# A change to a kernel

A Trainium2 kernel in Tile for eight cores. Each change is traced through the code before it is run; then its result is given, and at the end why.

## The inputs

From the reference program:

~~~python
kernel_name = 'mk_conv_preact_d2_conv_nchw256_r2_c597e8'
~~~

The reference program's inputs, by name, type and shape, before any split over the cores:

~~~text
x: bfloat16 [4, 128, 112, 112]
L0_conv_ln_gamma: bfloat16 [128]
L0_conv_ln_beta: bfloat16 [128]
L0_conv_w_qkv: bfloat16 [384, 128]
L0_conv_b_qkv: bfloat16 [384]
L0_conv_w_out: bfloat16 [128, 128]
L0_conv_b_out: bfloat16 [128]
L1_conv_Wqkv: bfloat16 [128, 384]
L1_conv_bqkv: bfloat16 [384]
L1_conv_dw_w: bfloat16 [128, 1, 3, 3]
L1_conv_dw_b: bfloat16 [128]
L1_conv_Wproj: bfloat16 [128, 128]
L1_conv_bproj: bfloat16 [128]
L1_conv_bn1_g: bfloat16 [128]
L1_conv_bn1_b: bfloat16 [128]
L1_conv_bn1_m: bfloat16 [128]
L1_conv_bn1_v: bfloat16 [128]
L1_conv_alpha1: bfloat16 [1]
L1_conv_Wfc1: bfloat16 [128, 1024]
L1_conv_bfc1: bfloat16 [1024]
L1_conv_Wfc2: bfloat16 [1024, 128]
L1_conv_bfc2: bfloat16 [128]
L1_conv_bn2_g: bfloat16 [128]
L1_conv_bn2_b: bfloat16 [128]
L1_conv_bn2_m: bfloat16 [128]
L1_conv_bn2_v: bfloat16 [128]
L1_conv_alpha2: bfloat16 [1]
~~~

## The kernel

This version passes the check below.

~~~python
from concourse import bass, mybir
from concourse.libnrt import PhysicalAddress, get_dma_mask_from_physical, logical_to_physical_core_id
from concourse.kernels.custom_comms.operand import DstId, remote_transfer
from concourse.masks import make_identity
F32 = mybir.dt.float32
BF = mybir.dt.bfloat16
ALU = mybir.AluOpType
AF = mybir.ActivationFunctionType
NT = 6272
WR = 896
def input_shard_spec():
    return {"x": (("core_a", "core_b"), None, "hbm", None)}
def chip_phys(arm):
    lg0 = arm.logical - arm.logical % 8
    return [logical_to_physical_core_id(lg, arm.node_id_4 & 1, trn_type="TRN2") for lg in range(lg0, lg0 + 8)]
def kernel(tc, ins, outs):
    nc = tc.nc
    x, out = ins["x"], outs[0]
    lpc = nc.allow_low_precision(reason="bf16 storage, fp32 accumulation")
    lpc.__enter__()
    V, A, P_, T = nc.vector, nc.scalar, nc.gpsimd, nc.tensor
    def mm(o, l, r, start=True, stop=True, tp=None):
        if tp is None:
            T.matmul(o, l, r, start=start, stop=stop)
        else:
            T.matmul(o, l, r, start=start, stop=stop, tile_position=tp)
    def exchange(dst, src):
        with tc.collective(replica_groups=[list(range(8))], shared_outs=[dst], sems=1) as cc:
            (recv,) = cc.sems
            inc = cc.remote_dma_broadcast_einops(dst, src, remote_sem=recv, repeat="R p f -> S p R f")
            cc.wait_inc(recv, inc, acquire=[dst])
    pid = V.partition_id()
    half = pid % 2
    pbase = (pid // 2) * 2
    pid_pe = T.partition_id()
    pbase_pe = (pid_pe // 2) * 2
    itop = nc.s_assert_within(8 + half * (pid - 9), 0, 8)
    ibot = nc.s_assert_within(pid + 1 + half * (7 - pid), 0, 8)
    with tc.sbuf_pool(name="const", bufs=1) as cp:
        rows = cp.tile([23, 128], BF, name="rows")
        rows0 = cp.tile([5, 128], BF, name="rows0")
        wpr = cp.tile([128, 128], BF, name="wpr")
        x1 = cp.tile([128, NT], BF, name="x1")
        t1 = cp.tile([128, NT], BF, name="t1")
        wq = cp.tile([128, 3, 128], BF, name="wq")
        wo = cp.tile([128, 128], BF, name="wo")
        W1 = cp.tile([128, 384], BF, name="W1")
        Wf1 = cp.tile([128, 1024], BF, name="Wf1")
        Wf2 = cp.tile([128, 8, 128], BF, name="Wf2")
        WP = cp.tile([128, 4, 128], BF, name="WP")
        dwb = cp.tile([128, 32, 9], BF, name="dwb")
        al = cp.tile([128, 2], BF, name="al")
        brow = cp.tile([128, 256], BF, name="brow")
        ident = cp.tile([128, 128], BF, name="ident")
        ones = cp.tile([128, 128], BF, name="ones")
        onesm = cp.tile([128, 1], BF, name="onesm")
        bones = cp.tile([128, 128], F32, name="bones")
        m01 = cp.tile([128, 2], F32, name="m01")
        ind = cp.tile([128, 2], BF, name="ind")
        mask16 = cp.tile([128, 32], F32, name="mask16")
        sm = cp.tile([128, 32], F32, name="sm")
        sm0 = cp.tile([128, 5], F32, name="sm0")
        epsc = cp.tile([128, 1], F32, name="epsc")
        negC = cp.tile([128, 1], F32, name="negC")
        WqT = cp.tile([128, 384], BF, name="WqT")
        Wc = cp.tile([128, 384], BF, name="Wc")
        woT = cp.tile([128, 128], BF, name="woT")
        svec = cp.tile([128, 16], F32, name="svec")
        smb = cp.tile([128, 8], BF, name="smb")
        st1 = cp.tile([128, 2], F32, name="st1")
        e1 = cp.tile([128, 8, 2], F32, name="e1")
        st2 = cp.tile([128, 2], F32, name="st2")
        e2 = cp.tile([128, 8, 2], F32, name="e2")
        bst = cp.tile([128, 14, 6], F32, name="bst")
        bst2 = cp.tile([128, 14, 6], F32, name="bst2")
        vecs = [("L0_conv_ln_gamma", 1), ("L0_conv_ln_beta", 1), ("L0_conv_b_qkv", 3), ("L0_conv_b_out", 1),
                ("L1_conv_bqkv", 3), ("L1_conv_dw_b", 1), ("L1_conv_bproj", 1), ("L1_conv_bn1_g", 1),
                ("L1_conv_bn1_b", 1), ("L1_conv_bn1_m", 1), ("L1_conv_bn1_v", 1), ("L1_conv_bfc1", 8),
                ("L1_conv_bfc2", 1), ("L1_conv_bn2_g", 1), ("L1_conv_bn2_b", 1), ("L1_conv_bn2_m", 1),
                ("L1_conv_bn2_v", 1)]
        col = {}
        off = 0
        for n, k in vecs:
            col[n] = off
            off += k
        def C(n, k=0):
            n = ("L0_conv_" if n in ("ln_gamma", "ln_beta", "b_qkv", "b_out") else "L1_conv_") + n
            return (sm0 if col[n] < 5 else sm)[:, col[n] + k:col[n] + k + 1]
        with tc.sbuf_pool(name="l0", bufs=1) as lp, tc.psum_pool(name="ps0", bufs=1) as pp:
            xs = lp.tile([128, NT], BF, name="xs")
            xf = x.rearrange("b c h w -> (b c) (h w)")
            make_identity(nc, ident[:])
            A.dma_start(out=wq[:], in_=ins["L0_conv_w_qkv"].rearrange("(j p) c -> p j c", p=128))
            for i, (n, k) in enumerate(vecs[:3]):
                A.dma_start(out=rows0[col[n]:col[n] + k, :], in_=ins[n].rearrange("(k p) -> k p", k=k))
            A.preload_act_table_set("natural_log_exp_and_others")
            for k in range(7):
                nc.sync.dma_start(out=xs[:, k * WR:(k + 1) * WR], in_=xf[:, k * WR:(k + 1) * WR])
            nc.sync.dma_start(out=rows[0:1, :], in_=ins["L0_conv_b_out"].rearrange("(k p) -> k p", k=1))
            nc.sync.dma_start(out=wo[:], in_=ins["L0_conv_w_out"][:, :])
            for i, (n, k) in enumerate(vecs):
                if i >= 4:
                    nc.sync.dma_start(out=rows[col[n] - 5:col[n] - 5 + k, :], in_=ins[n].rearrange("(k p) -> k p", k=k))
            nc.sync.dma_start(out=W1[:], in_=ins["L1_conv_Wqkv"][:, :])
            nc.sync.dma_start(out=al[:, 0:1], in_=ins["L1_conv_alpha1"].rearrange("(o a) -> o a", o=1).to_broadcast([128, 1]))
            nc.sync.dma_start(out=al[:, 1:2], in_=ins["L1_conv_alpha2"].rearrange("(o a) -> o a", o=1).to_broadcast([128, 1]))
            nc.sync.dma_start(out=brow[:], in_=ins["L1_conv_bqkv"].rearrange("(o n) -> o n", o=1)[:, 128:384].to_broadcast([128, 256]))
            nc.sync.dma_start(out=wpr[:], in_=ins["L1_conv_Wproj"][:, :])
            nc.sync.dma_start(out=Wf1[:], in_=ins["L1_conv_Wfc1"][:, :])
            nc.sync.dma_start(out=Wf2[:], in_=ins["L1_conv_Wfc2"].rearrange("(m p) o -> p m o", p=128))
            for s in range(4):
                nc.sync.dma_start(out=WP[32 * s:32 * s + 32], in_=ins["L1_conv_Wproj"].rearrange("(i e) o -> e i o", e=32))
                nc.sync.dma_start(out=dwb[32 * s:32 * s + 32].rearrange("p e t -> p (e t)"),
                                  in_=ins["L1_conv_dw_w"][32 * s:32 * s + 32].rearrange("e o a b -> o (e a b)").to_broadcast([32, 288]))
            NV = 2
            Vb = [lp.tile([128, 14, 4, 32], BF, name=f"Vb{i}") for i in range(NV)]
            idf = lp.tile([128, 128], F32, name="idf")
            cent = lp.tile([128, 128], F32, name="cent")
            P_.tensor_copy(idf[:], ident[:])
            P_.tensor_scalar(cent[:], ident[:], -1.0 / 128, None, op0=ALU.add)
            for i in range(NV):
                P_.memset(Vb[i][:], 0.0)
            V.memset(onesm[:], 1.0 / 128)
            V.memset(epsc[:], 1e-5)
            V.memset(negC[:], 0.0)
            V.memset(ind[:], 0.0)
            V.memset(ind[0:64, 0:1], 1.0)
            V.memset(ind[64:128, 1:2], 1.0)
            def masks():
                V.memset(ones[:], 1.0)
                b4 = lp.tile([128, 32], F32, name="b4")
                V.reduce_sum(b4[:], idf[:].rearrange("p (g k) -> p g k", k=4), axis=mybir.AxisListType.X)
                b16 = lp.tile([128, 8], F32, name="b16")
                V.reduce_sum(b16[:], idf[:].rearrange("p (g k) -> p g k", k=16), axis=mybir.AxisListType.X)
                V.tensor_scalar(b4[:], b4[:], 0.125, None, op0=ALU.mult)
                V.reduce_sum(m01[:], b16[:].rearrange("p (j t) -> p t j", t=2), axis=mybir.AxisListType.X)
                V.tensor_copy(bones[:].rearrange("p (g k) -> p g k", k=4), b4[:].rearrange("p (g o) -> p g o", o=1).to_broadcast([128, 32, 4]))
                V.tensor_scalar(mask16[:].rearrange("p (t k) -> p t k", t=2), m01[:].rearrange("p (t o) -> p t o", o=1).to_broadcast([128, 2, 16]), 0.25, None, op0=ALU.mult)
            def pa(nm="a"):
                return pp.tile([128, 512], F32, name=nm, tag="a", bufs=4)
            ps = pa()
            mm(ps[:, 0:5], rows0[:], ident[0:5, 0:5])
            A.activation(sm0[:], ps[:, 0:5], AF.Copy)
            ps = pa()
            for j in range(3):
                mm(ps[:, 128 * j:128 * j + 128], wq[:, j, :], ident[:])
            Wg = lp.tile([128, 384], F32, name="Wg")
            A.activation(Wg[:], ps[:, 0:384], AF.Copy, scale=C("ln_gamma"))
            A.activation(WqT[:], ps[:, 0:384], AF.Copy)
            ps = pa()
            mm(ps[:, 0:384], cent[:], Wg[:])
            A.activation(Wc[:, 0:128], ps[:, 0:128], AF.Copy, scale=0.25)
            A.activation(Wc[:, 128:256], ps[:, 128:256], AF.Copy)
            WvP = lp.tile([128, 2, 4, 16], BF, name="WvP")
            A.activation(WvP[:].rearrange("c p j d -> c j p d"), ps[:, 256:384].rearrange("c (j p d) -> c j p d", j=4, p=2), AF.Copy)
            P_.tensor_copy(smb[:, 0:1], C("ln_beta"))
            psq = pa()
            mm(psq[:, 0:1], WqT[:, 0:128], smb[:, 0:1])
            mm(psq[:, 1:2], WqT[:, 256:384], smb[:, 0:1])
            APC = [5, 8, 11]
            DPC = [i for i in range(14) if i not in APC]
            NA, ND = len(APC), len(DPC)
            asum = lp.tile([128, 2, NA], F32, name="asum")
            junk = lp.tile([128, 2 * NA, 448], BF, name="junk")
            for n, i in enumerate(DPC):
                V.bn_stats(bst[:, n, :], xs[:, 448 * i:448 * i + 448])
            for n, i in enumerate(APC):
                sl = slice(448 * i, 448 * i + 448)
                A.activation(junk[:, 2 * n, :], xs[:, sl], AF.Identity, accum_out=asum[:, 0, n:n + 1])
                A.activation(junk[:, 2 * n + 1, :], xs[:, sl], AF.Square, accum_out=asum[:, 1, n:n + 1])
            mv1 = lp.tile([128, 6], F32, name="mv1")
            V.bn_aggr(mv1[:, 0:2], bst[:, 0:ND, :])
            V.reduce_sum(mv1[:, 4:6], asum[:], axis=mybir.AxisListType.X)
            V.scalar_tensor_tensor(mv1[:, 1:2], mv1[:, 0:1], mv1[:, 0:1], mv1[:, 1:2], op0=ALU.mult, op1=ALU.add)
            V.tensor_scalar(mv1[:, 2:4], mv1[:, 0:2], ND / 14.0, None, op0=ALU.mult)
            V.scalar_tensor_tensor(st1[:], mv1[:, 4:6], 1.0 / NT, mv1[:, 2:4], op0=ALU.mult, op1=ALU.add)
            masks()
            bq = svec[:, 0:1]
            V.tensor_scalar(bq, psq[:, 0:1], C("b_qkv", 0), 0.25, op0=ALU.add, op1=ALU.mult)
            V.tensor_scalar(smb[:, 1:2], psq[:, 1:2], C("b_qkv", 2), None, op0=ALU.add)
            def warm(n, r):
                ps = pa()
                for _ in range(n):
                    mm(ps[:, 0:448], ident[:], r)
            warm(5, junk[:, 2 * NA - 1, :])
            bo = svec[:, 1:2]
            a1, a2, x1a, x1b, c2 = (svec[:, 6:7], svec[:, 7:8], svec[:, 8:9], svec[:, 9:10], svec[:, 10:11])
            bq1, bk1 = svec[:, 11:12], svec[:, 12:13]
            cs = cp.tile([128, 8], F32, name="cs")
            alf = lp.tile([128, 2], F32, name="alf")
            def late_prep():
                ps = pa()
                mm(ps[:, 0:23], rows[:], ident[0:23, 0:23])
                V.tensor_copy(sm[:, 5:28], ps[:, 0:23])
                ps = pa()
                mm(ps[:, 0:128], wo[:], ident[:])
                A.activation(woT[:], ps[:, 0:128], AF.Copy)
                ps = pa()
                mm(ps[:, 0:1], woT[:], smb[:, 1:2])
                V.tensor_scalar(bo, ps[:, 0:1], C("b_out"), None, op0=ALU.add)
            def l1_prep(stage):
                if stage == 0:
                    P_.tensor_copy(alf[:], al[:])
                    P_.tensor_copy(smb[:, 3:4], C("dw_b"))
                    for n, bn in enumerate(("bn1", "bn2")):
                        P_.tensor_copy(cs[:, n:n + 1], C(bn + "_v"))
                    A.activation(cs[:, 0:2], cs[:, 0:2], AF.Ln, bias=epsc[:])
                elif stage == 1:
                    A.activation(cs[:, 0:2], cs[:, 0:2], AF.Exp, scale=-0.5)
                    for n, (bn, a_) in enumerate((("bn1", a1), ("bn2", a2))):
                        P_.tensor_tensor(cs[:, 2:3], cs[:, n:n + 1], C(bn + "_g"), op=ALU.mult)
                        P_.tensor_tensor(a_, cs[:, 2:3], alf[:, n:n + 1], op=ALU.add)
                        P_.tensor_tensor(cs[:, 3:4], cs[:, 2:3], C(bn + "_m"), op=ALU.mult)
                        P_.tensor_tensor(cs[:, 4 + n:5 + n], C(bn + "_b"), cs[:, 3:4], op=ALU.subtract)
                else:
                    ps = pa()
                    mm(ps[:, 0:1], wpr[:], smb[:, 3:4])
                    V.tensor_tensor(cs[:, 7:8], ps[:, 0:1], C("bproj"), op=ALU.add)
                    V.scalar_tensor_tensor(c2, C("bfc2"), a2, cs[:, 5:6], op0=ALU.mult, op1=ALU.add)
            def gn_scale(e, s_ap, nb_ap, tag):
                w = lp.tile([128, 8], F32, name="gnw" + tag)
                p = pa()
                for i in range(2):
                    mm(p[:, 0:2], bones[:], e[:, bass.ds(pbase_pe + i, 1), :].rearrange("p a f -> p (a f)"), start=(i == 0), stop=(i == 1))
                V.tensor_copy(w[:, 2:4], p[:, 0:2])
                V.scalar_tensor_tensor(w[:, 4:5], w[:, 2:3], w[:, 2:3], w[:, 3:4], op0=ALU.mult, op1=ALU.subtract)
                V.tensor_scalar(w[:, 4:5], w[:, 4:5], -1.0, 0.0, op0=ALU.mult, op1=ALU.max)
                A.activation(w[:, 5:6], w[:, 4:5], AF.Ln, bias=epsc[:])
                A.activation(s_ap, w[:, 5:6], AF.Exp, scale=-0.5)
                V.scalar_tensor_tensor(nb_ap, w[:, 2:3], -1.0, s_ap, op0=ALU.mult, op1=ALU.mult)
            def stats_out(bs, st, tag):
                mv = lp.tile([128, 2], F32, name="mv" + tag)
                V.bn_aggr(mv[:], bs[:])
                V.tensor_copy(st[:, 0:1], mv[:, 0:1])
                V.scalar_tensor_tensor(st[:, 1:2], mv[:, 0:1], mv[:, 0:1], mv[:, 1:2], op0=ALU.mult, op1=ALU.add)
            exchange(e1[:], st1[:])
            s1, o1 = svec[:, 2:3], svec[:, 3:4]
            gn_scale(e1, s1, o1, "1")
            st = [dict() for _ in range(7)]
            GR = [(0, 8), (8, 6)]
            def tl(k, nm, shape, bufs, dt=BF):
                st[k][nm] = lp.tile(shape, dt, name=nm, tag=nm, bufs=bufs)
                return st[k][nm]
            def A1(k):
                g = tl(k, "g", [128, WR], 3)
                sq = tl(k, "sq", [128, WR], 2)
                (V if k < 1 else P_).tensor_scalar(g[:], xs[:, k * WR:(k + 1) * WR], s1, o1, op0=ALU.mult, op1=ALU.add)
                (V if k < 1 else P_).tensor_tensor(sq[:], g[:], g[:], op=ALU.mult)
            def A2(k):
                g, sq = st[k]["g"], st[k]["sq"]
                ps = pa()
                for c in range(7):
                    mm(ps[:, c:c + 1], g[:, 128 * c:128 * c + 128], onesm[:])
                for c in range(7):
                    mm(ps[:, 8 + c:9 + c], sq[:, 128 * c:128 * c + 128], onesm[:])
                ln = tl(k, "ln", [128, 3, 16], 2, F32)
                A.activation(ln[:, 0, :].rearrange("p (a b) -> p a b", a=2)[:, :, 0:7],
                             ps[:, 0:16].rearrange("p (a b) -> p a b", a=2)[:, :, 0:7], AF.Copy)
                E = V if k == 0 else P_
                E.tensor_tensor(ln[:, 1, 0:7], ln[:, 0, 0:7], ln[:, 0, 0:7], op=ALU.mult)
                E.tensor_tensor(ln[:, 1, 0:7], ln[:, 0, 8:15], ln[:, 1, 0:7], op=ALU.subtract)
                E.tensor_scalar(ln[:, 1, 0:7], ln[:, 1, 0:7], 0.0, None, op0=ALU.max)
            def A2b(k):
                ln = st[k]["ln"]
                rs = tl(k, "rs", [128, 8], 2)
                A.activation(ln[:, 2, 0:7], ln[:, 1, 0:7], AF.Ln, bias=epsc[:])
                A.activation(rs[:, 0:7], ln[:, 2, 0:7], AF.Exp, scale=-0.5)
            def spread(ps, lo, col):
                t = lo
                while t < lo + 448:
                    c = t // 128
                    e = min(lo + 448, 128 * c + 128)
                    mm(ps[:, t - lo:e - lo], col(c), ident[:, t - 128 * c:e - 128 * c])
                    t = e
            def A3(k):
                g, rs = st[k]["g"], st[k]["rs"]
                xn = tl(k, "xn", [128, WR], 2)
                xnv = xn[:].rearrange("p (w r c) -> p r w c", r=8, c=8)
                for hh in range(2):
                    ps = pa()
                    lo = 448 * hh
                    spread(ps, lo, lambda c: rs[:, c:c + 1].to_broadcast([128, 128]))
                    V.tensor_tensor(xnv[:, 4 * hh:4 * hh + 4], g[:, lo:lo + 448].rearrange("p (r w c) -> p r w c", r=4, c=8),
                                    ps[:, 0:448].rearrange("p (r w c) -> p r w c", r=4, c=8), op=ALU.mult)
            def KK(k, hh):
                w0, nw = GR[hh]
                lo, n = 64 * w0, 64 * nw
                xn = st[k]["xn"]
                if hh == 0:
                    tl(k, "Q", [128, WR], 2)
                    tl(k, "Km", [128, 14, 2, 64], 2)
                Km = st[k]["Km"]
                ps = pa()
                mm(ps[:, 0:n], Wc[:, 128:256], xn[:, lo:lo + n])
                ks = lp.tile([128, 512], BF, name="ks", tag="ks", bufs=2)
                A.activation(ks[:, 0:n], ps[:, 0:n], AF.Copy)
                kv = ks[:, 0:n].rearrange("p (w t) -> p w t", t=64)
                V.tensor_scalar(Km[:, w0:w0 + nw, 0, :], kv, m01[:, 0:1], None, op0=ALU.mult)
                V.tensor_scalar(Km[:, w0:w0 + nw, 1, :], kv, m01[:, 1:2], None, op0=ALU.mult)
            def QQ(k, hh):
                w0, nw = GR[hh]
                lo, n = 64 * w0, 64 * nw
                xn, Q = st[k]["xn"], st[k]["Q"]
                ps = pa()
                mm(ps[:, 0:n], Wc[:, 0:128], xn[:, lo:lo + n])
                A.activation(Q[:, lo:lo + n], ps[:, 0:n], AF.Identity, bias=bq)
            def VV(k, hh):
                w0, nw = GR[hh]
                lo, n = 64 * w0, 64 * nw
                xn = st[k]["xn"]
                vb = Vb[k % NV]
                ps = pa()
                for w in range(nw):
                    for p in range(2):
                        mm(ps[64 * p:64 * p + 64, 64 * w:64 * w + 64], xn[:, lo + 64 * w:lo + 64 * w + 64],
                           WvP[:, p].rearrange("c j d -> c (j d)"), tp=(0, 64 * p))
                vc = lp.tile([128, 512], BF, name="vc", tag="vc", bufs=2)
                V.tensor_copy(vc[:, 0:n], ps[:, 0:n])
                vcv = vc[:, 0:n].rearrange("p (w j d) -> p w j d", j=4, d=16)
                P_.tensor_copy(vb[0:64, w0:w0 + nw, :, 0:16], vcv[0:64])
                P_.tensor_copy(vb[64:128, w0:w0 + nw, :, 16:32], vcv[64:128])
            def SS(k, hh, jj):
                w0, nw = GR[hh]
                Q, Km = st[k]["Q"], st[k]["Km"]
                sp = st[k]["sp%d%d" % (hh, jj)] = pp.tile([128, 2, 512], F32, name="s", tag="s", bufs=2)
                for w in range(nw):
                    for j2 in range(2):
                        j = 2 * jj + j2
                        mm(sp[:, j2, 64 * w:64 * w + 64], Km[32 * j:32 * j + 32, w0 + w].rearrange("p a t -> p (a t)"),
                           Q[32 * j:32 * j + 32, 64 * (w0 + w):64 * (w0 + w) + 64], tp=(32 * j, 0))
            def EE(k, hh, jj):
                n = 64 * GR[hh][1]
                if jj == 0:
                    st[k]["P%d" % hh] = lp.tile([128, 4, n], BF, name="P%d" % hh, tag="P%d" % hh, bufs=2)
                Ph, sp = st[k]["P%d" % hh], st[k]["sp%d%d" % (hh, jj)]
                A.activation(Ph[:, 2 * jj:2 * jj + 2, :], sp[:, :, 0:n], AF.Exp, bias=negC[:])
            def PV(k, hh):
                w0, nw = GR[hh]
                lo, n = 64 * w0, 64 * nw
                Ph, vb = st[k]["P%d" % hh], Vb[k % NV]
                if hh == 0:
                    tl(k, "osb", [128, WR], 2)
                po = pa()
                for w in range(nw):
                    for j in range(4):
                        mm(po[32 * j:32 * j + 32, 64 * w:64 * w + 64], vb[:, w0 + w, j, :], Ph[:, j, 64 * w:64 * w + 64], tp=(0, 32 * j))
                A.activation(st[k]["osb"][:, lo:lo + n], po[:, 0:n], AF.Copy)
            def ZZ(k):
                zp = pa()
                for hh in range(2):
                    w0, nw = GR[hh]
                    Ph = st[k]["P%d" % hh]
                    for pr in range(nw // 2):
                        for j in range(4):
                            c = 8 * (w0 // 2 + pr) + 2 * j
                            mm(zp[:, c:c + 2], Ph[:, j, 128 * pr:128 * pr + 128], ind[:])
                rz = tl(k, "rz", [128, 56], 2)
                V.reciprocal(rz[:], zp[:, 0:56])
                rzx = tl(k, "rzx", [128, 7, 128], 2)
                (V if k == 6 else P_).tensor_copy(rzx[:].rearrange("p a (h d) -> p (a h) d", d=16), rz[:].rearrange("p (h o) -> p h o", o=1).to_broadcast([128, 56, 16]))
            def NO(k):
                rzx, o_sb = st[k]["rzx"], st[k]["osb"]
                on = tl(k, "on", [128, WR], 2)
                for hh in range(2):
                    lo = 448 * hh
                    ps = pa()
                    spread(ps, lo, lambda c: rzx[:, c, :])
                    V.tensor_tensor(on[:, lo:lo + 448], o_sb[:, lo:lo + 448], ps[:, 0:448], op=ALU.mult)
            def PR(k, hh):
                onv = st[k]["on"][:].rearrange("p (w r c) -> p r w c", r=8, c=8)
                for _ in range(1):
                    lo = k * WR + 448 * hh
                    ps = pa()
                    mm(ps[:, 0:448], woT[:], onv[:, 4 * hh:4 * hh + 4])
                    V.scalar_tensor_tensor(x1[:, lo:lo + 448], ps[:, 0:448], bo, xs[:, lo:lo + 448], op0=ALU.add, op1=ALU.add)
                    V.bn_stats(bst2[:, 2 * k + hh, :], x1[:, lo:lo + 448])
            def do(f, k, *a):
                if 0 <= k < 7:
                    f(k, *a)
            msch = tc.manual_schedule(engines={mybir.EngineType.PE, mybir.EngineType.Activation, mybir.EngineType.DVE})
            for t in range(-3, 7):
                if t == 1:
                    msch.__enter__()
                if t == 0:
                    SS(0, 0, 0)
                do(SS, t, 0, 1)
                do(EE, t, 0, 0)
                do(A1, t + 3)
                do(KK, t + 1, 0)
                do(PV, t - 1, 1)
                do(A2, t + 2)
                do(PR, t - 2, 0)
                do(SS, t, 1, 0)
                do(EE, t, 0, 1)
                do(QQ, t + 1, 0)
                do(ZZ, t - 1)
                do(VV, t + 1, 0)
                do(PR, t - 2, 1)
                if t == -2:
                    warm(3, st[0]["sq"][:, 0:448])
                do(SS, t, 1, 1)
                do(EE, t, 1, 0)
                do(KK, t + 1, 1)
                do(PV, t, 0)
                do(NO, t - 1)
                do(A2b, t + 2)
                if t in (2, 3, 4):
                    l1_prep(t - 2)
                if t >= 0:
                    do(SS, t + 1, 0, 0)
                do(EE, t, 1, 1)
                do(A3, t + 2)
                do(QQ, t + 1, 1)
                do(VV, t + 1, 1)
                if t == -3:
                    late_prep()
            PV(6, 1)
            ZZ(6)
            PR(5, 0)
            PR(5, 1)
            NO(6)
            PR(6, 0)
            PR(6, 1)
            msch.__exit__(None, None, None)
            stats_out(bst2, st2, "2")
            exchange(e2[:], st2[:])
            s2, o2 = svec[:, 4:5], svec[:, 5:6]
            gn_scale(e2, s2, o2, "2")
        l1ctx = tc.sbuf_pool(name="l1", bufs=1)
        lp = l1ctx.__enter__()
        with tc.psum_pool(name="ps1", bufs=1) as pp:
            W1s = lp.tile([128, 384], BF, name="W1s")
            V.tensor_scalar(W1s[:], W1[:], s2, None, op0=ALU.mult)
            V.tensor_copy(smb[:, 2:3], o2)
            V.tensor_scalar(smb[:, 4:5], st2[:, 0:1], float(NT), None, op0=ALU.mult)
            ps = pp.tile([128, 512], F32, name="k", tag="m", bufs=1)
            mm(ps[:, 384:385], W1[:, 0:128], smb[:, 2:3])
            mm(ps[:, 385:386], W1[:, 128:256], smb[:, 2:3])
            mm(ps[:, 0:256], smb[:, 2:3].to_broadcast([128, 128]), W1[:, 128:384])
            mm(ps[:, 256:384], smb[:, 4:5].to_broadcast([128, 128]), W1s[:, 256:384])
            V.tensor_tensor(bq1, ps[:, 384:385], C("bqkv", 0), op=ALU.add)
            nbk = lp.tile([128, 128], BF, name="nbk")
            bvr = lp.tile([128, 128], F32, name="bvr")
            svr = lp.tile([128, 128], F32, name="svr")
            V.scalar_tensor_tensor(nbk[:], ps[:, 0:128], -1.0, brow[:, 0:128], op0=ALU.mult, op1=ALU.subtract)
            V.tensor_tensor(smb[:, 5:6], ps[:, 385:386], C("bqkv", 1), op=ALU.add)
            gl = lp.tile([128, 1], BF, name="gl")
            A.activation(gl[:], s2, AF.Gelu)
            def l1_late():
                V.tensor_copy(bk1, smb[:, 5:6])
                V.tensor_tensor(bvr[:], ps[:, 128:256], brow[:, 128:256], op=ALU.add)
                V.tensor_copy(svr[:], ps[:, 256:384])
                V.tensor_tensor(cs[:, 6:7], cs[:, 7:8], o2, op=ALU.add)
                V.scalar_tensor_tensor(x1b, cs[:, 6:7], a1, cs[:, 4:5], op0=ALU.mult, op1=ALU.add)
                V.tensor_tensor(x1a, a1, s2, op=ALU.mult)
            qp = lp.tile([128, 58, 114], BF, name="qp")
            P_.memset(qp[:, :, 0:1], 0.0)
            P_.memset(qp[:, :, 113:114], 0.0)
            pay = lp.tile([128, 256], BF, name="pay")
            e3 = lp.tile([128, 9, 256], BF, name="e3")
            P_.memset(e3[:, 8, :], 0.0)
            pctx = pp.tile([128, 132], F32, name="ctx", tag="ctx", bufs=1)
            vvt = [lp.tile([128, 4, 130], BF, name=f"vv{i}") for i in range(3)]
            for i in range(3):
                P_.memset(vvt[i][:, :, 128:130], 1.0)
            def qproj(t):
                ps = pp.tile([128, 512], F32, name="q", tag="q", bufs=2)
                mm(ps[:, 0:448], W1s[:, 0:128], x1[:, 448 * t:448 * t + 448])
                dst = qp[:, 1 + 4 * t:5 + 4 * t, 1:113]
                src = ps[:, 0:448].rearrange("p (r c) -> p r c", c=112)
                if t % 3 == 2:
                    V.tensor_scalar(dst, src, bq1, 0.0, op0=ALU.add, op1=ALU.max)
                else:
                    A.activation(dst, src, AF.Relu, bias=bq1)
            qproj(0)
            qproj(13)
            P_.tensor_copy(pay[:, 32:144], qp[:, 1, 1:113])
            P_.tensor_copy(pay[:, 144:256], qp[:, 56, 1:113])
            for gidx in range(13):
                cks = list(range(4 * gidx, min(49, 4 * gidx + 4)))
                n = len(cks)
                pk = pp.tile([128, 4, 128], F32, name="pk", tag="pk", bufs=2)
                pv = pp.tile([128, 4, 128], F32, name="pv", tag="pv", bufs=2)
                for i, c in enumerate(cks):
                    mm(pk[:, i, :], x1[:, 128 * c:128 * c + 128], W1s[:, 128:256])
                    mm(pv[:, i, :], x1[:, 128 * c:128 * c + 128], W1s[:, 256:384])
                kk = lp.tile([128, 4, 128], BF, name="kk", tag="kk", bufs=3)
                vv = vvt[gidx % 3]
                V.tensor_tensor(kk[:, 0:n, :], pk[:, 0:n, :], nbk[:].rearrange("p (o d) -> p o d", o=1).to_broadcast([128, n, 128]), op=ALU.max)
                A.activation(vv[:, 0:n, 0:128], pv[:, 0:n, :], AF.Copy)
                for i, c in enumerate(cks):
                    mm(pctx[:, 0:129], kk[:, i, :], vv[:, i, 0:129], start=(c == 0), stop=(c == 48))
            l1_late()
            cw = lp.tile([128, 130], F32, name="cw")
            V.scalar_tensor_tensor(cw[:, 128:129], bk1, float(NT), pctx[:, 128:129], op0=ALU.mult, op1=ALU.add)
            V.scalar_tensor_tensor(cw[:, 0:128], svr[:], bk1, pctx[:, 0:128], op0=ALU.mult, op1=ALU.add)
            V.scalar_tensor_tensor(cw[:, 0:128], bvr[:], cw[:, 128:129], cw[:, 0:128], op0=ALU.mult, op1=ALU.add)
            for i in range(4):
                sl = slice(32 * i, 32 * i + 32)
                V.tensor_tensor(pay[sl, 0:32], cw[sl, sl], mask16[sl, :], op=ALU.mult)
            exchange(e3[:, 0:8, :], pay[:])
            for t in range(1, 13):
                qproj(t)
            V.tensor_copy(qp[:, 0, 1:113], e3[:, bass.ds(itop, 1), 144:256].rearrange("p a n -> p (a n)"))
            V.tensor_copy(qp[:, 57, 1:113], e3[:, bass.ds(ibot, 1), 32:144].rearrange("p a n -> p (a n)"))
            cx = lp.tile([128, 32], F32, name="cx")
            V.tensor_tensor(cx[:], e3[:, bass.ds(pbase, 1), 0:32].rearrange("p a n -> p (a n)"),
                            e3[:, bass.ds(pbase + 1, 1), 0:32].rearrange("p a n -> p (a n)"), op=ALU.add)
            Wt = lp.tile([128, 9, 32], BF, name="Wt")
            V.tensor_tensor(Wt[:], dwb[:].rearrange("p e t -> p t e"), cx[:].rearrange("p (o e) -> p o e", o=1).to_broadcast([128, 9, 32]), op=ALU.mult)
            xsc = lp.tile([128, NT], BF, name="xsc")
            for k in range(7):
                P_.tensor_scalar(xsc[:, k * WR:(k + 1) * WR], x1[:, k * WR:(k + 1) * WR], x1a, x1b, op0=ALU.mult, op1=ALU.add)
        with tc.psum_pool(name="ps2", bufs=1) as pp:
            ims = {}
            def bank():
                return pp.tile([128, 512], F32, name="c", tag="c", bufs=8)
            def conv(u):
                ns = 4 if u < 3 else 2
                pc = [bank() for _ in range(4)]
                for tap in range(9):
                    dy, dx = tap // 3, tap % 3
                    for i in range(4):
                        for s in range(ns):
                            r0 = 16 * u + 4 * s + dy
                            mm(pc[i][32 * s:32 * s + 32, 0:448], Wt[32 * i:32 * i + 32, tap, :],
                               qp[32 * i:32 * i + 32, r0:r0 + 4, dx:dx + 112], start=(tap == 0), stop=(tap == 8), tp=(32 * i, 32 * s))
                ims[u] = [lp.tile([128, 448], BF, name=f"im{i}", tag=f"im{i}", bufs=2) for i in range(4)]
                n = 32 * ns
                for i in range(4):
                    if i % 2 == 0:
                        A.activation(ims[u][i][0:n], pc[i][0:n, 0:448], AF.Copy)
                    else:
                        V.tensor_copy(ims[u][i][0:n], pc[i][0:n, 0:448])
            def proj(u):
                ns = 4 if u < 3 else 2
                im = ims[u]
                pr = [bank() for _ in range(ns)]
                for i in range(4):
                    for s in range(ns):
                        mm(pr[s][:, 0:448], WP[32 * s:32 * s + 32, i, :], im[i][32 * s:32 * s + 32, :], start=(i == 0), stop=(i == 3), tp=(32 * s, 0))
                for s in range(ns):
                    sl = slice(1792 * u + 448 * s, 1792 * u + 448 * s + 448)
                    if s == 3:
                        tm = lp.tile([128, 448], BF, name="tm", tag="tm", bufs=2)
                        A.activation(tm[:], pr[s][:, 0:448], AF.Copy, scale=a1)
                        P_.tensor_tensor(t1[:, sl], tm[:], xsc[:, sl], op=ALU.add)
                    else:
                        V.scalar_tensor_tensor(t1[:, sl], pr[s][:, 0:448], a1, xsc[:, sl], op0=ALU.mult, op1=ALU.add)
            wps = bank()
            for _ in range(8):
                mm(wps[:, 0:448], ident[:], qp[:, 9:13, 1:113])
            conv(0)
            for u in range(1, 4):
                conv(u)
                proj(u - 1)
            proj(3)
        l1ctx.__exit__(None, None, None)
        ffn_phase(tc, nc, mm, x1, t1, Wf1, Wf2, C, a2, c2, out)
def ffn_phase(tc, nc, mm, x1, t1, Wf1, Wf2, C, a2, c2, out):
    V, A = nc.vector, nc.scalar
    NCH = 7
    CW = NT // NCH
    with tc.sbuf_pool(name="ffn", bufs=1) as fp, tc.psum_pool(name="ps3", bufs=1) as pp:
        ys = [fp.tile([128, CW], BF, name=f"y{k}") for k in range(NCH)]
        rv = [fp.tile([128, 8, CW], BF, name=f"rv{k}") for k in range(NCH)]
        of = out.rearrange("b c (s h) w -> c b s (h w)", s=2)
        with tc.collective(replica_groups=[list(range(8))], shared_outs=[r[:] for r in rv], sems=NCH) as cc:
            for k in range(NCH):
                lo = CW * k
                h = fp.tile([128, 8, CW], BF, name="h", tag="h", bufs=2)
                r = fp.tile([128, CW], BF, name="r", tag="r", bufs=2)
                nc.gpsimd.tensor_scalar(x1[:, lo:lo + CW], x1[:, lo:lo + CW], c2, None, op0=ALU.add)
                V.scalar_tensor_tensor(r[:], t1[:, lo:lo + CW], a2, x1[:, lo:lo + CW], op0=ALU.mult, op1=ALU.add)
                for m in range(8):
                    ps = pp.tile([128, 2, 512], F32, name="f1", tag="f1", bufs=3)
                    for s in range(2):
                        mm(ps[:, s, 0:448], Wf1[:, 128 * m:128 * m + 128], t1[:, lo + 448 * s:lo + 448 * s + 448])
                    A.activation(h[:, m, :].rearrange("p (s n) -> p s n", s=2), ps[:, :, 0:448], AF.Gelu, bias=C("bfc1", m))
                for s in range(2):
                    p2 = pp.tile([128, 512], F32, name="f2", tag="f2", bufs=2)
                    for m in range(8):
                        mm(p2[:, 0:448], Wf2[:, m, :], h[:, m, 448 * s:448 * s + 448], start=(m == 0), stop=(m == 7))
                    V.scalar_tensor_tensor(ys[k][:, 448 * s:448 * s + 448], p2[:, 0:448], a2, r[:, 448 * s:448 * s + 448], op0=ALU.mult, op1=ALU.add)
            for arm in tc.SwitchCoreId([mybir.EngineType.Pool, mybir.EngineType.SP], n=128):
                phys_of = chip_phys(arm)
                me = arm.logical % 8
                pa = PhysicalAddress.from_phys(phys_of[0])
                mask = get_dma_mask_from_physical(arm.pa.phys, phys_of[0])
                for k in range(NCH):
                    cc.remote_dma_fused([remote_transfer(dst_ids=[DstId(rid=pa.rid, pnc=pa.pnc)], dma_engine_mask=mask,
                                                         remote_sem=cc.sems[k].sem, src=ys[k][:], dst=rv[k][:, me])])
                if me == 0:
                    tot = sum(bin(get_dma_mask_from_physical(p, phys_of[0])).count("1") for p in phys_of)
                    for k in range(NCH):
                        cc.wait_inc(cc.sems[k], tot, acquire=[rv[k][:]])
                        for b in range(4):
                            nc.sync.dma_start(out=of[:, b, :, k * CW:(k + 1) * CW], in_=rv[k][:, 2 * b:2 * b + 2, :])
~~~

## The check

Each version is built for the chip and then run in the instruction-level simulator with its race detector on. The run must end, and the outputs must be finite and agree with the reference within bounds. A version can fail by a data race, a semaphore race, a deadlock, NaN or inf, wrong values, a read of memory that it has not written, or a refusal by the build. The simulator fills memory that was never written with NaN and refuses most reads of bytes that still belong to an earlier tile. Tile gives a tile its slot at its first write; tiles of one tag take their slots in the order in which the code first writes them, while other ready work may be reordered; a deadlock over slots is found when the kernel is built.

## Change 1, to the kernel above

~~~diff
--- before.py
+++ after.py
@@ -7,6 +7,8 @@
 ALU = mybir.AluOpType
 AF = mybir.ActivationFunctionType
 NT = 6272
+SMAX = 78.0
+ZLO = 1e5
 WR = 896
 def input_shard_spec():
     return {"x": (("core_a", "core_b"), None, "hbm", None)}
@@ -122,15 +124,18 @@
                 P_.memset(Vb[i][:], 0.0)
             V.memset(onesm[:], 1.0 / 128)
             V.memset(epsc[:], 1e-5)
-            V.memset(negC[:], 0.0)
+            onef = lp.tile([1, 128], F32, name="onef")
+            V.memset(onef[:], 1.0)
+            rzm = lp.tile([128, 56], BF, name="rzm")
             V.memset(ind[:], 0.0)
             V.memset(ind[0:64, 0:1], 1.0)
             V.memset(ind[64:128, 1:2], 1.0)
+            b16 = lp.tile([128, 8], F32, name="b16")
+            B16 = lp.tile([128, 128], F32, name="B16")
             def masks():
                 V.memset(ones[:], 1.0)
                 b4 = lp.tile([128, 32], F32, name="b4")
                 V.reduce_sum(b4[:], idf[:].rearrange("p (g k) -> p g k", k=4), axis=mybir.AxisListType.X)
-                b16 = lp.tile([128, 8], F32, name="b16")
                 V.reduce_sum(b16[:], idf[:].rearrange("p (g k) -> p g k", k=16), axis=mybir.AxisListType.X)
                 V.tensor_scalar(b4[:], b4[:], 0.125, None, op0=ALU.mult)
                 V.reduce_sum(m01[:], b16[:].rearrange("p (j t) -> p t j", t=2), axis=mybir.AxisListType.X)
@@ -188,6 +193,45 @@
             bq1, bk1 = svec[:, 11:12], svec[:, 12:13]
             cs = cp.tile([128, 8], F32, name="cs")
             alf = lp.tile([128, 2], F32, name="alf")
+            def shift_bound():
+                P_.tensor_copy(B16[:].rearrange("p (g k) -> p g k", k=16), b16[:].rearrange("p (g o) -> p g o", o=1).to_broadcast([128, 8, 16]))
+                bw = lp.tile([128, 12], F32, name="bw")
+                G = lp.tile([128, 2, 128], BF, name="G")
+                T1 = lp.tile([128, 256], BF, name="T1")
+                T2 = lp.tile([128, 128], F32, name="T2")
+                P_.tensor_copy(smb[:, 6:7], bq)
+                ps = pa()
+                for i in range(2):
+                    mm(ps[:, 128 * i:128 * i + 128], Wc[:, 128 * i:128 * i + 128], Wc[:, 128 * i:128 * i + 128])
+                for i in range(2):
+                    V.tensor_tensor(G[:, i, :], ps[:, 128 * i:128 * i + 128], B16[:], op=ALU.mult)
+                ps = pa()
+                mm(ps[:, 0:128], G[:, 1, :], G[:, 0, :])
+                mm(ps[:, 128:256], G[:, 0, :], G[:, 1, :])
+                V.tensor_copy(T1[:], ps[:, 0:256])
+                ps = pa()
+                mm(ps[:, 0:128], T1[:, 128:256], T1[:, 0:128])
+                mm(ps[:, 128:256], T1[:, 0:128], T1[:, 128:256])
+                mm(ps[:, 256:257], G[:, 1, :], smb[:, 6:7])
+                V.tensor_copy(T2[:], ps[:, 128:256])
+                V.tensor_tensor(bw[:, 1:2], ps[:, 256:257], bq, op=ALU.mult)
+                V.tensor_tensor(T2[:], ps[:, 0:128], T2[:], op=ALU.mult)
+                V.reduce_sum(bw[:, 0:1], T2[:], axis=mybir.AxisListType.X)
+                ps = pa()
+                mm(ps[:, 0:2], B16[:], bw[:, 0:2])
+                V.tensor_scalar(bw[:, 2:4], ps[:, 0:2], 1e-30, None, op0=ALU.max)
+                A.activation(bw[:, 4:6], bw[:, 2:4], AF.Ln)
+                A.activation(bw[:, 6:7], bw[:, 4:5], AF.Exp, scale=0.125)
+                A.activation(bw[:, 7:8], bw[:, 5:6], AF.Exp, scale=0.5)
+                V.tensor_scalar(bw[:, 8:9], bw[:, 6:7], 128.0, None, op0=ALU.mult)
+                V.scalar_tensor_tensor(bw[:, 8:9], bw[:, 7:8], 128.0 ** 0.5, bw[:, 8:9], op0=ALU.mult, op1=ALU.add)
+                ps = pa()
+                mm(ps[0:1, 0:128], bw[:, 8:9], idf[:])
+                V.reduce_max(bw[0:1, 9:10], ps[0:1, 0:128], axis=mybir.AxisListType.X)
+                ps = pa()
+                mm(ps[:, 0:1], onef[:], bw[0:1, 9:10])
+                V.tensor_scalar(bw[:, 10:11], ps[:, 0:1], -1.02, SMAX, op0=ALU.mult, op1=ALU.add)
+                V.tensor_scalar(negC[:], bw[:, 10:11], 0.0, None, op0=ALU.min)
             def late_prep():
                 ps = pa()
                 mm(ps[:, 0:23], rows[:], ident[0:23, 0:23])
@@ -355,7 +399,13 @@
                             c = 8 * (w0 // 2 + pr) + 2 * j
                             mm(zp[:, c:c + 2], Ph[:, j, 128 * pr:128 * pr + 128], ind[:])
                 rz = tl(k, "rz", [128, 56], 2)
-                V.reciprocal(rz[:], zp[:, 0:56])
+                zc = tl(k, "zc", [128, 56], 2, F32)
+                V.tensor_scalar(zc[:], zp[:, 0:56], 1e-30, None, op0=ALU.max)
+                V.reciprocal(rz[:], zc[:])
+                if k == 0:
+                    P_.tensor_copy(rzm[:], rz[:])
+                else:
+                    P_.tensor_tensor(rzm[:], rzm[:], rz[:], op=ALU.max)
                 rzx = tl(k, "rzx", [128, 7, 128], 2)
                 (V if k == 6 else P_).tensor_copy(rzx[:].rearrange("p a (h d) -> p (a h) d", d=16), rz[:].rearrange("p (h o) -> p h o", o=1).to_broadcast([128, 56, 16]))
             def NO(k):
@@ -414,6 +464,7 @@
                 do(VV, t + 1, 1)
                 if t == -3:
                     late_prep()
+                    shift_bound()
             PV(6, 1)
             ZZ(6)
             PR(5, 0)
@@ -422,6 +473,56 @@
             PR(6, 0)
             PR(6, 1)
             msch.__exit__(None, None, None)
+            def true_max(k, hh):
+                w0, nw = GR[hh]
+                n = 64 * nw
+                Q, Km = st[k]["Q"], st[k]["Km"]
+                Ph = st[k]["P%d" % hh] = lp.tile([128, 4, n], BF, name="P%d" % hh, tag="P%d" % hh, bufs=2)
+                for pr in range(nw // 2):
+                    for jj in range(2):
+                        sp = pp.tile([128, 2, 512], F32, name="s", tag="s", bufs=2)
+                        for j2 in range(2):
+                            j = 2 * jj + j2
+                            for w2 in range(2):
+                                w = w0 + 2 * pr + w2
+                                mm(sp[64 * w2:64 * w2 + 64, j2, 0:128], Q[32 * j:32 * j + 32, 64 * w:64 * w + 64],
+                                   Km[32 * j:32 * j + 32, w].rearrange("p a t -> p (a t)"), tp=(32 * j, 64 * w2))
+                        sv = sp[:, :, 0:128].rearrange("p a (b t) -> p a b t", t=64)
+                        mx = lp.tile([128, 2, 2], F32, name="mx", tag="mx", bufs=2)
+                        sd = lp.tile([128, 2, 2, 64], F32, name="sd", tag="sd", bufs=2)
+                        se = lp.tile([128, 2, 128], BF, name="se", tag="se", bufs=2)
+                        V.reduce_max(mx[:], sv, axis=mybir.AxisListType.X)
+                        for j2 in range(2):
+                            V.tensor_tensor(sd[:, j2], sv[:, j2], mx[:, j2].rearrange("p (b o) -> p b o", o=1).to_broadcast([128, 2, 64]), op=ALU.subtract)
+                        A.activation(se[:], sd[:].rearrange("p a b t -> p a (b t)"), AF.Exp)
+                        ps = pa()
+                        for j2 in range(2):
+                            mm(ps[:, 128 * j2:128 * j2 + 128], se[:, j2, :], ident[:])
+                        V.tensor_copy(Ph[:, 2 * jj:2 * jj + 2, 128 * pr:128 * pr + 128], ps[:, 0:256].rearrange("p (a q) -> p a q", a=2))
+            fl = lp.tile([128, 2], F32, name="fl")
+            fi = lp.tile([1, 1], mybir.dt.int32, name="fi")
+            V.reduce_max(fl[:, 0:1], rzm[:], axis=mybir.AxisListType.X)
+            ps = pa()
+            mm(ps[0:1, 0:128], fl[:, 0:1], idf[:])
+            V.reduce_max(fl[0:1, 1:2], ps[0:1, 0:128], axis=mybir.AxisListType.X)
+            V.tensor_scalar(fi[:], fl[0:1, 1:2], 1.0 / ZLO, None, op0=ALU.is_gt)
+            bad = nc.values_load(fi[0:1, 0:1], min_val=0, max_val=1)
+            with tc.If(bad != 0):
+                for k in range(7):
+                    A1(k)
+                    A2(k)
+                    A2b(k)
+                    A3(k)
+                    for hh in range(2):
+                        KK(k, hh)
+                        QQ(k, hh)
+                        VV(k, hh)
+                        true_max(k, hh)
+                        PV(k, hh)
+                    ZZ(k)
+                    NO(k)
+                    for hh in range(2):
+                        PR(k, hh)
             stats_out(bst2, st2, "2")
             exchange(e2[:], st2[:])
             s2, o2 = svec[:, 4:5], svec[:, 5:6]
~~~

### Trace

1. The diff, hunk by hunk.
 - Constants `SMAX = 78.0` and `ZLO = 1e5`.
 - `V.memset(negC[:], 0.0)` goes. `onef` [1,128] F32 and `rzm` [128,56] BF arrive. `b16` moves out of `masks()`, and `B16` [128,128] F32 is new.
 - `shift_bound()`: tiles `bw`, `G`, `T1`, `T2`, column 6 of `smb`, PSUM tag `a`; its last line writes `negC`.
 - `ZZ`: new `zc` (two slots), clamp, reciprocal from `zc`, running maximum in `rzm` on GpSimd.
 - The call of `shift_bound()` after `late_prep()` at t = -3.
 - `true_max`, a flag `fi`, `values_load`, and `tc.If` that redoes all seven blocks.

2. Who writes `negC` before its first read? The only reader is `EE`, `bias=negC[:]`, first called at t = 0. The writer is `V.tensor_scalar(negC[:], bw[:, 10:11], 0.0, None, op0=ALU.min)`, issued at t = -3. All 128 partitions of `bw[:, 10:11]` come from `ps[:, 0:1]`, the product of `onef` [1,128] and `bw[0:1, 9:10]`, so K = 1 and M = 128. Tile tracks the cross-engine dependency. Closed.

3. The other inputs of `shift_bound`. `b16` is reduced in `masks()`, called before the loop; `bq` is written after `masks()`; `Wc[:, 0:256]` is written by two activations. In `smb`, columns 0 to 5 are used elsewhere, and 6 is free. `bw` columns in order: 0 and 1 from VectorE, 2:4 from the clamp, 4:6 from Ln, 6 and 7 from Exp, 8 from two operations, 9 only in partition 0 and read only there, 10 last. No column is read early.

4. Operand rules. `V.tensor_tensor(T2[:], ps[:, 0:128], T2[:])` has one PSUM input, because `ps[:, 128:256]` was copied to `T2` first. The Trainium skill (PSUM) says that a VectorE instruction may take at most one tensor input from PSUM; this line, `G`'s line and `bw[:, 1:2]` each take one. GpSimd touches only `B16`, `b16`, `bq`, `smb`, `rzm`, `rz`, all in SBUF. Matmul pairs match in dtype: `Wc` with `Wc`, `G` with `smb` in BF, `B16` with `bw`, `bw` with `idf`, `onef` with `bw` in F32.

5. Do the values make sense? `G` holds the two Gram matrices masked to heads of 16. The two products combine to the trace of a fourth power, summed per head by `B16`; `0.125` takes the eighth root. The bound is 128 times that plus the bias term, and `negC = min(0, 78 - 1.02*bound)`. For a moderate bound `negC` is 0, the old value. Even a shifted case divides out in Z. The clamp at 1e-30 keeps Ln finite.

6. Slots of tag `a` at t = -3. `gn_scale` for `e1` takes its tile earlier in code and waits for the exchange. The tiles of `late_prep` and `shift_bound` come after it; the exchange needs only `st1`, which uses none of them. Each new `ps` is read before the next `pa()` plus three, so four slots suffice. No cycle.

7. `ZZ`. `zp[:, 0:56]` is fully written: pairs 0 to 6, j 0 to 3, two columns each, 56. At k = 0 `rzm` is copied, at k = 1 to 6 maximised, each needing that block's `rz`. In manual scheduling VectorE sees the clamp then the reciprocal, in the order of their data. The GpSimd update is not an input of `rzx`. Closed.

8. Is the `If` taken? The flag is `max(rz) > 1e-5`, that is, some Z below 1e5. With `negC` = 0 and scores near zero Z is near 64, so rz is near 0.0156 and the flag is 1. The slow path is therefore likely to run, and must be right.

9. `true_max`, first trip k=0, hh=0, pr=0, jj=0. For j2 = 0, 1 and w2 = 0, 1 the output is `sp[64*w2:64*w2+64, j2, 0:128]`: 64 queries by 128 (head parity, key). Could different row tiles meet in one bank? `sp` is [128,2,512] F32, two banks, and j = 2*jj + j2, so row tile 32*j goes to bank j2 alone. Both w2 share the row tile and lie in different quadrants, so each start clears only its own. K = 32 at partition 32*j and M = 64 at 64*w2 match `tp=(32 * j, 64 * w2)`. The 32-row by 64-column shape is new here; the Trainium skill speaks of 32-aligned row and column groups whose position follows the operands' start partitions, and this does.

10. The data layout. `mx` is [128,2,2] over 64 keys, `sd` subtracts it, and `se` is at most 1. The matmul with `ident` transposes to partition (parity, key), column 64*w2 + query, stored in `Ph[:, j, 128*pr + ...]`. `SS` gave the same layout: partition (a t), column 64*w + query. For hh=1, w0 = 8 and three pairs fill columns 0 to 383, the whole n = 384. A middle trip, pr = 2 in hh = 0, fills 256 to 383. The row shift is common to all keys of one head and query, so `ZZ` cancels it; each Z is at least about 1.

11. The rest of the branch. `A1` to `A3` rebuild `g`, `sq`, `rs`, `xn`; `KK` creates `Q` and `Km` at hh = 0; `VV` fills `Vb[k % 2]`, whose zero halves stay; `PV` makes `osb`; `PR` rewrites all of `x1` and `bst2`, from `xs`, which is unchanged. So a second pass does not accumulate. Tags: `P0` and `P1` have two slots each and `PV` and `ZZ` release them per k; `mx`, `sd`, `se` are consumed at once. Tags `a` and `s` remain 4 + 2*2 = 8 banks.

12. Flag and control. `fl[:, 0:1]` covers 128 partitions, its transpose row is reduced in partition 0, `fi` is written as int32 0 or 1 and loaded after. `st2` is formed from `bst2` after the `If`, with no collective inside the branch. Each core may decide alone without leaving peers waiting. Added space is a few KiB beside large free room.

13. Forecast. No write is missing and no cycle appears. The riskiest new access is the set of matmuls into `sp` from several row tiles, closed by `sp[64 * w2:64 * w2 + 64, j2, 0:128]`, which gives each row tile its own bank. What remains is the build's view of the 32 by 64 tile and of the large `If`; nothing printed speaks against either. A pass is expected.

Verdict before the run: it passes the check (chance of passing: 75 in 100).

### Result

The version was refused by the build.

~~~text
AssertionError: tensor_tensor on nc.gpsimd: max with in0 dt.bfloat16, in1 dt.bfloat16 and out dt.bfloat16 has no Pool-engine datapath: with a floating-point out the Pool engine runs only pow, or add, subtract and mult on floating-point inputs (neuron-cc: NCC_IBIR766 "the Pool engine only supports pow/add/subtract/mult for float TensorTensor", or NCC_IXCG966 / NCC_IXCG083 when in0 is a 32- or 64-bit integer); use nc.vector.tensor_tensor
~~~

## Trying a fix

The message refuses a GpSimd `tensor_tensor` whose op is max and whose two inputs and output are bfloat16: with a floating-point output the Pool engine runs only pow, add, subtract and mult. The only printed line that matches is the one the change added in `ZZ`, `P_.tensor_tensor(rzm[:], rzm[:], rz[:], op=ALU.max)`; `rzm` and `rz` are both BF. Block 0 takes the copy branch, so the refused call is first built for k = 1. Step 4 checked only that these operands lie in SBUF. The running maximum has to stay, on an engine with this operation, and the message names `nc.vector.tensor_tensor`. The other printed GpSimd `tensor_tensor` calls use mult, add or subtract, and `true_max` reduces on VectorE, so no other line needs mending.

~~~diff
--- before.py
+++ after.py
@@ -406,5 +406,5 @@
                     P_.tensor_copy(rzm[:], rz[:])
                 else:
-                    P_.tensor_tensor(rzm[:], rzm[:], rz[:], op=ALU.max)
+                    V.tensor_tensor(rzm[:], rzm[:], rz[:], op=ALU.max)
                 rzx = tl(k, "rzx", [128, 7, 128], 2)
                 (V if k == 6 else P_).tensor_copy(rzx[:].rearrange("p a (h d) -> p (a h) d", d=16), rz[:].rearrange("p (h o) -> p h o", o=1).to_broadcast([128, 56, 16]))
~~~

VectorE accepts the maximum, and both inputs start at partition 0. In the manual order it follows the reciprocal that writes `rz`; at k = 1 it also waits for the GpSimd copy of block 0, which needs only an earlier reciprocal. No cycle or new slot arises. The refusal may have hidden later ones: the 32-row by 64-column matmuls, `values_load` and the large `If` have not yet been built. They carry most of the remaining risk, but a pass is more likely. Chance of passing: 70 in 100.

The patched version passed the check.

The run confirms that the build accepts the maximum on VectorE and that the whole version then passes; the patched version was not run on a chip. The patch cures the fault for the check: `rzm` still holds the running maximum of every block, so the flag keeps its meaning. It gives up GpSimd as the place of that update, so six maxima per pass over the blocks now stand in VectorE's queue. How often the flag fires was not shown.

## Why change 1 failed

The rule that decides comes from the build's message: a floating-point two-tensor operation on GpSimd may only be one of the few arithmetic operations listed there, and a maximum is not one of them. Before the change every GpSimd `tensor_tensor` used mult, add or subtract, so none broke it: the kernel kept no running maximum, and `ZZ` gave GpSimd nothing but a copy.

On a chip. The build refuses this version, so no program exists and nothing reaches a chip.

The trace in hindsight. Step 4 went wrong. It checked the GpSimd operands only by memory: "GpSimd touches only `B16`, `b16`, `bq`, `smb`, `rzm`, `rz`, all in SBUF". The operation itself was never checked for that engine; step 7 then spoke of `rzm` as "maximised" and closed. `A2` uses `ALU.max` on GpSimd only in a `tensor_scalar` form, so the two-tensor form was an untried combination.

Step 6 holds: `st1` needs no tile of tag `a`, and in `late_prep` and `shift_bound` every `ps` is read before the next `pa()`. Step 13 left only the 32 by 64 tile and the large `If` as open questions for the build, and so passed over the GpSimd maximum. The patched version keeps both and was accepted, so neither was the obstacle.

Step 12 calls the free room "large" without a figure.

To carry over. When a change adds a two-tensor operation on GpSimd, check the ALU operation and dtypes against what that engine runs, not only that its operands lie in SBUF; here a floating-point max was outside add, subtract, mult and pow.
